# A change to a kernel

A Trainium2 kernel in Tile for eight cores. Each change is traced through the code before it is run; then its result is given, and at the end why.

## The inputs

From the reference program:

~~~python
kernel_name = 'mk_hybrid_d1_jaxref_r8_ef69be'
~~~

The reference program's inputs, by name, type and shape, before any split over the cores:

~~~text
L0_attn_a_hidden_states: bfloat16 [2, 1024, 256]
L0_attn_a_Wq: bfloat16 [256, 256]
L0_attn_a_bq: bfloat16 [256]
L0_attn_a_Wk: bfloat16 [256, 256]
L0_attn_a_bk: bfloat16 [256]
L0_attn_a_Wv: bfloat16 [256, 256]
L0_attn_a_bv: bfloat16 [256]
L0_attn_a_Wo: bfloat16 [256, 256]
L0_attn_a_bo: bfloat16 [256]
L0_attn_b_wq: bfloat16 [256, 256]
L0_attn_b_wk: bfloat16 [256, 64]
L0_attn_b_wv: bfloat16 [256, 64]
L0_attn_b_wo: bfloat16 [256, 256]
L0_ffn_w_gate: bfloat16 [256, 1024]
L0_ffn_w_up: bfloat16 [256, 1024]
L0_ffn_w_down: bfloat16 [1024, 256]
~~~

## The kernel

This version passes the check below.

~~~python
from contextlib import ExitStack, nullcontext
import ml_dtypes
import numpy as np
from concourse import bass, mybir
from concourse.libnrt import (
    PhysicalAddress,
    get_dma_mask_from_physical,
    logical_to_physical_core_id,
)
F32 = mybir.dt.float32
BF16 = mybir.dt.bfloat16
F16 = mybir.dt.float16
I32 = mybir.dt.int32
AF = mybir.ActivationFunctionType
OP = mybir.AluOpType
ENG = mybir.EngineType
P = 128
D = 256
H = 32
HD = 8
EPS = 1e-5
SCALE = 1.0 / float(np.sqrt(8.0))
GROUPS = [list(range(8))]
KVW = 208
def input_shard_spec():
    return {}
def _peer(arm, rank):
    base = arm.logical - arm.logical % 8
    me = int(arm) % 128
    ph = logical_to_physical_core_id(base + rank, arm.node_id_4, trn_type="TRN2") % 128
    return PhysicalAddress.from_phys(ph), get_dma_mask_from_physical(me, ph)
def _split_engines(masks):
    n = 16 // len(masks)
    taken, out = 0, []
    for m in masks:
        free = [e for e in range(16) if (m & ~taken) >> e & 1][:n]
        assert len(free) == n
        s = sum(1 << e for e in free)
        taken |= s
        out.append(s)
    return out, n
def kernel(tc, ins, outs):
    nc = tc.nc
    V, A, G, T, S = nc.vector, nc.scalar, nc.gpsimd, nc.tensor, nc.sync
    x_in = ins["L0_attn_a_hidden_states"]
    out = outs[0]
    bf = ml_dtypes.bfloat16
    j = np.arange(P)[:, None]
    i = np.arange(P)[None, :]
    eye = np.eye(P, dtype=np.float32)
    negd0 = np.where(j < i, -1e10, 0.0).astype(np.float32)
    keep0 = (j >= i).astype(np.float32)
    keep1 = (j < i).astype(np.float32)
    c_tab = nc.inline_tensor(np.concatenate([eye, negd0, keep0, keep1], axis=1).astype(bf), name="ctab")
    c_eyeh = nc.inline_tensor(eye.astype(np.float16), name="eyeh")
    keepw = np.stack([keep1 if (k % 4) > 0 else np.ones_like(keep1) for k in range(8)]).astype(bf)
    c_keepw = nc.inline_tensor(keepw, name="keepw")
    blk = (np.arange(P)[:, None] // HD == np.arange(16)[None, :]).astype(bf)
    c_blk = nc.inline_tensor(blk, name="blk")
    winm = np.zeros((P, 15, P), np.float32)
    winm[:, 7, :] = np.where(i < j, -1e10, 0.0)
    winm[:, 6, :] = np.where(i >= j, -1e10, 0.0)
    c_win = nc.inline_tensor(winm.reshape(P, 15 * P).astype(bf), name="winm")
    jrow = np.tile(np.repeat(3 - np.arange(4), 64), 2).reshape(1, 512)
    c_j = nc.inline_tensor(np.ascontiguousarray(np.broadcast_to(jrow, (P, 512)).astype(np.int32)), name="jtab")
    with ExitStack() as es:
        cp = es.enter_context(tc.sbuf_pool(name="const", bufs=1))
        wp = es.enter_context(tc.sbuf_pool(name="work", bufs=2))
        pp = es.enter_context(tc.sbuf_pool(name="probs", bufs=4))
        ps_s = es.enter_context(tc.psum_pool(name="ps_s", bufs=2))
        ps_m = es.enter_context(tc.psum_pool(name="ps_m", bufs=2))
        ps_pv = es.enter_context(tc.psum_pool(name="ps_pv", bufs=2))
        pid = S.partition_id()
        xt = cp.tile([P, 8, D], BF16, name="xt")
        xrows = x_in[:, :, :].flatten().rearrange("(r f) -> r f", f=D)
        batch_row = (pid // 4) * 1024
        def load_x(s):
            base = ((pid + s) % 4) * 256 + batch_row
            S.dma_start(
                out=xt[:, 2 * s : 2 * s + 2, :],
                in_=xrows[bass.ds(base, 256), :].rearrange("(t p) f -> p t f", p=P),
            )
        def load_w(eng, name, cols):
            t = cp.tile([P, 2, cols], BF16, name="w_" + name)
            eng.dma_start(out=t[:], in_=ins[name].rearrange("(k p) c -> p k c", p=P))
            return t
        def load_col(eng, name):
            t = cp.tile([P, 2], BF16, name="c_" + name)
            with nc.allow_non_contiguous_dma(reason="bias columns"):
                eng.dma_start(out=t[:], in_=ins[name].rearrange("(k p) -> p k", p=P))
            return t
        def load_row(eng, name):
            t = cp.tile([P, D], BF16, name="r_" + name)
            eng.dma_start(out=t[:], in_=ins[name][:].partition_broadcast(P))
            return t
        blkm = cp.tile([P, 16], BF16, name="blkm")
        A.dma_start(out=blkm[:], in_=c_blk[:, :])
        wq = load_w(A, "L0_attn_a_Wq", D)
        own = ((pid) % 4) * 256 + batch_row
        for t in range(2):
            S.dma_start(out=xt[:, t, :], in_=xrows[bass.ds(own + t * P, P), :])
        identh_t = cp.tile([P, P], F16, name="identh")
        S.dma_start(out=identh_t[:], in_=c_eyeh[:, :])
        identh = identh_t[:]
        wk = load_w(S, "L0_attn_a_Wk", D)
        bqc = load_col(S, "L0_attn_a_bq")
        bkc = load_col(S, "L0_attn_a_bk")
        wv = load_w(S, "L0_attn_a_Wv", D)
        bvb = load_row(S, "L0_attn_a_bv")
        load_x(1)
        load_x(2)
        load_x(3)
        xh = cp.tile([64, 4, D], BF16, name="xh")
        S.dma_start(out=xh[:], in_=xrows[bass.ds(pid * 256, 256), :].rearrange("(a p) f -> p a f", p=64))
        bob = load_row(S, "L0_attn_a_bo")
        wg = load_w(S, "L0_ffn_w_gate", 1024)
        wu = load_w(S, "L0_ffn_w_up", 1024)
        wd = cp.tile([P, 2, 4, D], BF16, name="wd")
        S.dma_start(out=wd[:], in_=ins["L0_ffn_w_down"].rearrange("(g p j) c -> p g j c", g=2, p=P))
        jt = cp.tile([P, 512], I32, name="jt")
        S.dma_start(out=jt[:], in_=c_j[:, :])
        wqb0 = load_w(S, "L0_attn_b_wq", D)
        wkb0 = load_w(S, "L0_attn_b_wk", 64)
        wvb = load_w(S, "L0_attn_b_wv", 64)
        ct = cp.tile([P, 4, P], BF16, name="ct")
        S.dma_start(out=ct[:], in_=c_tab[:, :].rearrange("p (a f) -> p a f", a=4))
        ident, nd0, kp0, kp1 = (ct[:, a, :] for a in range(4))
        kpw_t = cp.tile([P, P], BF16, name="kpw_t")
        S.dma_start(out=kpw_t[:], in_=c_keepw[bass.ds(pid, 1), :, :].rearrange("o p f -> (o p) f"))
        woh = cp.tile([P, 2, D], BF16, name="woh")
        wobh = cp.tile([P, 2, D], BF16, name="wobh")
        woa_v = ins["L0_attn_a_Wo"].rearrange("(k i d) n -> i k d n", i=2, d=8)
        wob_v = ins["L0_attn_b_wo"].rearrange("(v c i d) n -> c i v d n", v=8, c=2, i=2)
        for i2 in range(2):
            for c2 in range(2):
                S.dma_start(out=woh[c2 * 64 : c2 * 64 + 64, i2, :], in_=woa_v[i2, c2 * 8 : c2 * 8 + 8])
                S.dma_start(out=wobh[c2 * 64 : c2 * 64 + 64, i2, :], in_=wob_v[c2, i2])
        wz = cp.tile([P, 512], BF16, name="wz")
        V.memset(wz[:], 0.0)
        mhalf = cp.tile([P, 1], F32, name="mhalf")
        G.memset(mhalf[:], -0.5)
        epst = cp.tile([P, 1], F32, name="epst")
        V.memset(epst[:], EPS)
        warm = cp.tile([P, 1], F32, name="warm")
        A.activation(warm[:], epst[:], AF.Sqrt)
        msk = cp.tile([P, 16, 64], BF16, name="msk")
        V.tensor_copy(msk[:], blkm[:].unsqueeze(2).to_broadcast([P, 16, 64]))
        def evac_T(src, n=P, dst=None, tag="xnT"):
            pst = ps_m.tile([P, 2, P], F16, name="ps_t", tag="m")
            for c in range(2):
                newest_T[0] = T.transpose(pst[:, c, :], src[:, c * P : (c + 1) * P], identh)
            if dst is None:
                dst = wp.tile([P, 2, n], F16, name="xT", tag=tag + str(n))[:]
            newest_xT[0] = V.tensor_copy(dst, pst[:, :, 0:n])
            return dst
        xn_pad = [cp.tile([P, D], F16, name="xn_pad%d" % k) for k in range(3)]
        cT_pad = [cp.tile([P, 192], BF16, name="cT_pad%d" % k) for k in range(2)]
        hb_pad = [cp.tile([P, 9 * 64], BF16, name="hb_pad%d" % k) for k in range(2)]
        turn = {"xn": 0, "cT": 0, "hb": 0}
        def padded(kind, tiles):
            turn[kind] += 1
            return tiles[turn[kind] % len(tiles)]
        newest_xn = [None]
        newest_xT = [None]
        newest_aggr = [None]
        newest_T = [None]
        newest_sqrt = [None]
        newest_pow = [None]
        def stats(xa, n):
            st = wp.tile([n, 6], F32, name="st", tag="st")
            V.bn_stats(st[:], xa)
            mv = wp.tile([n, 2], F32, name="mv", tag="mv")
            newest_aggr[0] = V.bn_aggr(mv[:], st[:])
            return mv
        def rstd_pool(mv, n):
            ve = wp.tile([n, 1], F32, name="ve", tag="ve")
            V.tensor_scalar(ve[:], mv[:, 1:2], EPS, None, OP.add)
            r = wp.tile([n, 1], F32, name="r", tag="r")
            newest_pow[0] = G.tensor_tensor(r[:], ve[:], mhalf[0:n, :], OP.pow)
            return r
        def rstd_act(mv, n):
            sd = wp.tile([n, 1], F32, name="sd", tag="sd")
            newest_sqrt[0] = A.activation(sd[:], mv[:, 1:2], AF.Sqrt, bias=epst[0:n])
            r = wp.tile([n, 1], F32, name="ra", tag="ra")
            V.reciprocal(r[:], sd[:])
            return r
        def normed(xa, mv, r, n):
            xn = wp.tile([P, D], F16, name="xn", tag="xn") if n == P else padded("xn", xn_pad)
            newest_xn[0] = V.tensor_scalar(xn[0:n], xa, mv[:, 0:1], r[:], OP.subtract, OP.mult)
            return xn[:]
        KT = [cp.tile([P, 8, P], BF16, name="KT%d" % c) for c in range(2)]
        VA = cp.tile([P, 8, H, 9], BF16, name="VA")
        QB = [[cp.tile([P, 16, P], BF16, name="QB%d%d" % (h, c)) for c in range(2)] for h in range(2)]
        xbo = cp.tile([64, 4, D], F32, name="xbo")
        def expand_q(dst, q, tok, n=16):
            for a in range(0, 16, n):
                ins_ = V.tensor_tensor(dst[:, a : a + n, tok], q[:, tok].unsqueeze(1).to_broadcast([P, n, 64]),
                                       msk[:, a : a + n], OP.mult)
            return ins_
        HALF = (slice(0, 64), slice(64, P))
        def proj_q(t, xnT, c, eng, ps=None):
            psq = (ps or ps_m).tile([P, P], F32, name="psq", tag="s" if ps else "m")
            for kt in range(2):
                T.matmul(psq[:], wq[:, kt, c * P : (c + 1) * P], xnT[:, kt, :], start=kt == 0, stop=kt == 1)
            qs = wp.tile([P, P], BF16, name="qs", tag="qs")
            if eng is A:
                A.activation(qs[:], psq[:], AF.Identity, bias=bqf[:, c : c + 1])
            else:
                V.tensor_scalar(qs[:], psq[:], bqf[:, c : c + 1], None, OP.add)
            return qs
        def proj_k(t, xnT, cs):
            psk = ps_m.tile([P, 2, P], F32, name="psk", tag="m")
            for c in cs:
                for kt in range(2):
                    newest_proj[0] = T.matmul(psk[:, c, :], wk[:, kt, c * P : (c + 1) * P], xnT[:, kt, :],
                             start=kt == 0, stop=kt == 1)
            for c in cs:
                V.tensor_scalar(KT[c][:, t, :], psk[:, c, :], bkf[:, c : c + 1], None, OP.add)
        def proj_v(t, xnT):
            psv = ps_m.tile([P, D], F32, name="psv", tag="m")
            for kt in range(2):
                newest_proj[0] = T.matmul(psv[:], xnT[:, kt, :], wv[:, kt, :], start=kt == 0, stop=kt == 1)
            newest_v[0] = V.tensor_tensor(VA[:, t, :, 0:8], psv[:].rearrange("p (h d) -> p h d", d=8),
                            bvb[:].rearrange("p (h d) -> p h d", d=8), OP.add)
        newest_proj = [None]
        newest_v = [None]
        bqf = cp.tile([P, 2], F32, name="bqf")
        bkf = cp.tile([P, 2], F32, name="bkf")
        newest = [None]
        newest_cT = [None]
        newest_c = [None]
        newest_pv = [None]
        late = [None]
        def scores(u):
            sp = ps_s.tile([P, 1024], F32, name="sp", tag="s")
            neg = u["neg"]
            for b in range(2):
                q = u["q"](b)
                dst = sp[:, b * 512 : b * 512 + 512]
                if len(q.shape) == 3:
                    qdst = dst.rearrange("p (h t) -> p h t", h=q.shape[1])
                else:
                    qdst = dst.rearrange("p (v h t) -> p v h t", v=q.shape[1], h=q.shape[2])
                newest[0] = T.matmul(qdst, u["kt"], q, start=True, stop=neg is None)
                if neg is not None:
                    T.matmul(dst.rearrange("p (h t) -> p h t", t=64), ident,
                             neg.unsqueeze(1).to_broadcast([P, 8, 64]), start=False, stop=True)
            u["pr"] = pp.tile([P, 1024], BF16, name="pr", tag="p")
            A.activation(u["pr"][:], sp[:], AF.Exp, scale=SCALE)
            if u["keep"] is not None:
                pr3 = u["pr"][:].rearrange("p (h t) -> p h t", t=64)
                V.tensor_tensor(pr3, pr3, u["keep"].unsqueeze(1).to_broadcast([P, 16, 64]), OP.mult)
        def weigh(u):
            for k in range(8):
                newest_pv[0] = T.matmul(u["out"](k), u["pr"][:, k * P : (k + 1) * P], u["v"](k),
                         start=u["first"] and k == 0, stop=u["last"], skip_group_check=True)
        def keep_warm(n):
            wps = ps_pv.tile([P, 512], F32, name="warm_ps", tag="pv")
            with tc.issue_after(newest[0].ins):
                for _ in range(n):
                    newest[0] = T.matmul(wps[:], ident, QB[0][0][:, 0:4, :].rearrange("p h t -> p (h t)"),
                                         start=True, stop=True)
        pending = []
        chains = []
        near_end = [False]
        def advance():
            room = 420
            for ch in list(chains):
                if ch not in chains or (near_end[0] and ch["urgent"] != "late"):
                    continue
                ch["wait"] -= 1
                if ch["wait"] <= 0 and (ch["cost"] <= room or ch["urgent"]):
                    room -= ch["cost"]
                    with tc.issue_after(newest[0].ins):
                        step = next(ch["gen"], None)
                    if step is None:
                        chains.remove(ch)
                    else:
                        ch["wait"], ch["cost"] = step
        def finish(*names):
            while any(not names or ch["name"] in names for ch in chains):
                for ch in chains[::-1]:
                    if ch in chains and next(ch["gen"], None) is None:
                        chains.remove(ch)
        lock = [None]
        def hold(me):
            while lock[0] is not None and lock[0] is not me:
                yield 1, 0
            lock[0] = me
        def push(u, lag=2):
            if u is not None:
                scores(u)
                pending.append(u)
            while len(pending) > (lag if u is not None else 0):
                w = pending.pop(0)
                weigh(w)
                if w["after"] is not None:
                    name, gen, urgent = w["after"]()
                    chains.append(dict(name=name, gen=gen(urgent), urgent=urgent, cost=0, wait=0))
            if u is not None:
                advance()
            else:
                last = chains.pop()["gen"]
                ch = chains.pop()
                while ch["wait"] < 50:
                    ch["wait"], ch["cost"] = next(ch["gen"])
                late[0] = ch["gen"]
                with tc.high_priority():
                    newest[0] = newest_pv[0]
                    keep_warm(3)
                    next(last)
                    next(last)
                    newest[0] = newest_c[0]
                    keep_warm(2)
                    with tc.issue_after(newest_cT[0].ins):
                        next(late[0])
                    next(last)
                    with tc.issue_after(newest_xn[0].ins), tc.issue_after(newest[0].ins):
                        finish()
                    keep_warm(5)
                    for _ in last:
                        pass
        rl_all = cp.tile([P, 8, 16], F32, name="rl_all")
        def attn_out(n, parts, w, xres):
            rl = rl_all[:, n, :]
            cx = wp.tile([P, 16, 8], BF16, name="cxh", tag="cxh")
            for sl, pv in parts:
                V.reciprocal(rl[sl, :], pv[:, :, 8])
            for sl, pv in parts:
                V.tensor_tensor(cx[sl], pv[:, :, 0:8], rl[sl, :].unsqueeze(2).to_broadcast([pv.shape[0], 16, 8]), OP.mult)
            yield 2, 70
            pst = ps_m.tile([P, P], BF16, name="ps_c", tag="m")
            newest_c[0] = T.transpose(pst[:], cx[:].rearrange("p h d -> p (h d)"), ident)
            cT = padded("cT", cT_pad)
            newest_cT[0] = V.tensor_copy(cT[:, 0:P], pst[:])
            yield 1, 260
            pso = ps_m.tile([P, D], F32, name="pso", tag="m")
            for i2 in range(2):
                newest[0] = T.matmul(pso[:], cT[:, i2 * 64 : i2 * 64 + P], w[:, i2, :], start=i2 == 0, stop=i2 == 1)
            x1 = wp.tile([64, D], F32, name="x1", tag="x1", bufs=4)
            V.tensor_tensor(x1[:], pso[0:64], xres, OP.add)
            return x1
        def ln_T(x1, dst=None, final=False):
            mv = stats(x1, 64)
            r = rstd_act(mv, 64) if final else rstd_pool(mv, 64)
            if not final:
                yield 1, 0
            xn = normed(x1, mv, r, 64)
            yield 4 if final else 3, 130
            return evac_T(xn, 64, dst)
        def send_flag(after):
            flat = rl_all[:].rearrange("p a b -> p (a b)")
            cl = cp.tile([P, P], F32, name="flag_cl")
            G.tensor_scalar(cl[:], flat, 1e-30, 1e25, OP.max, OP.min)
            eq = cp.tile([P, P], BF16, name="flag_eq")
            V.tensor_tensor(eq[:], cl[:], flat, OP.is_equal)
            cnt = ps_pv.tile([P, P], F32, name="flag_cnt", tag="pv")
            T.matmul(cnt[:], ones[:], eq[:], start=True, stop=True)
            junk = cp.tile([1, P], F32, name="flag_junk")
            sm = cp.tile([1, 1], F32, name="flag_sum")
            with tc.issue_after(after.ins):
                A.activation(junk[:], cnt[0:1, :], AF.Identity, accum_out=sm[:])
            A.activation(flag[:], sm[:].to_broadcast([1, 32]), AF.Copy, scale=-1.0, bias=float(P * P))
            to_rank0(flag[:], flags[:])
        bad = cp.tile([1, 1], I32, name="bad")
        def count_flags():
            tot = cp.tile([1, 4], F32, name="tot")
            G.tensor_tensor(tot[:], flags[:, 0:4, 0], flags[:, 4:8, 0], OP.add)
            G.tensor_tensor(tot[:, 0:2], tot[:, 0:2], tot[:, 2:4], OP.add)
            G.tensor_tensor(tot[:, 0:1], tot[:, 0:1], tot[:, 1:2], OP.add)
            G.tensor_copy(bad[:], tot[:, 0:1])
        wg4 = wg[:].rearrange("p k (g q j) -> p k g j q", g=2, j=4)
        wu4 = wu[:].rearrange("p k (g q j) -> p k g j q", g=2, j=4)
        def final_ffn(x1, hT, dst):
            with tc.issue_after(newest_xT[0].ins):
                next(late[0])
            gu = [[ps_m.tile([P, 4, 64], F32, name=n, tag="m")[:] for n in ("pg", "pu")]]
            gu.append([ps_s.tile([P, 4, 64], F32, name=n, tag="s")[:] for n in ("pg", "pu")])
            shape = dict(ga=4, hh=4, ke=4, mx=2, mn=2, lo=3)
            tiles = {n: wp.tile([P, 2, w, 64], I32 if n == "ke" else F32, name=n, tag=n) for n, w in shape.items()}
            both = wp.tile([P, 2, 2, 4, 64], BF16, name="th", tag="th")
            sets = []
            for g in range(2):
                for dst_ps, w4 in zip(gu[g], (wg4, wu4)):
                    for jj in range(4):
                        for kt in range(2):
                            newest[0] = T.matmul(dst_ps[:, jj, :], w4[:, kt, g, jj, :], hT[:, kt, :],
                                                 start=kt == 0, stop=kt == 1)
                sets.append({n: t[:, g] for n, t in tiles.items()})
                sets[g].update(hb=both[:, 0, g], mk=both[:, 1, g], kf=tiles["ke"][:, g].bitcast(F32))
            hb = padded("hb", hb_pad)
            steps = (
                lambda g, s: A.activation(s["ga"], gu[g][0], AF.Silu),
                lambda g, s: V.tensor_tensor(s["hh"], s["ga"], gu[g][1], OP.mult),
                lambda g, s: V.scalar_tensor_tensor(s["ke"], s["hh"].bitcast(I32), 0x7FFFFFFC,
                                                    jt[:, 0:256].rearrange("p (j q) -> p j q", j=4),
                                                    OP.bitwise_and, OP.bitwise_or),
                lambda g, s: A.activation(s["hb"], s["hh"], AF.Copy),
                lambda g, s: V.tensor_tensor(s["mx"], s["kf"][:, 0:2], s["kf"][:, 2:4], OP.max),
                lambda g, s: V.tensor_tensor(s["mn"], s["kf"][:, 0:2], s["kf"][:, 2:4], OP.min),
                lambda g, s: V.tensor_tensor(s["lo"][:, 0], s["mx"][:, 0], s["mx"][:, 1], OP.min),
                lambda g, s: V.tensor_tensor(s["lo"][:, 1], s["mn"][:, 0], s["mn"][:, 1], OP.max),
                lambda g, s: V.tensor_tensor(s["lo"][:, 2], s["lo"][:, 0], s["lo"][:, 1], OP.max),
                lambda g, s: V.tensor_tensor(s["mk"], s["kf"], s["lo"][:, 2].unsqueeze(1).to_broadcast([P, 4, 64]),
                                             OP.is_ge),
                lambda g, s: V.tensor_tensor(hb[:, (1 - g) * 256 : (2 - g) * 256].rearrange("p (j q) -> p j q", j=4),
                                             s["hb"], s["mk"], OP.mult),
            )
            order = ((0, 0), (0, 1), (1, 0), (2, 0), (3, 0), (1, 1), (4, 0), (5, 0), (2, 1), (3, 1), (6, 0), (7, 0),
                     (4, 1), (5, 1), (8, 0), (6, 1), (9, 0), (7, 1), (10, 0), (8, 1), (9, 1), (10, 1))
            prev = None
            for n, g in order:
                if n == 0:
                    silu = steps[n](g, sets[g])
                elif n == 3:
                    steps[n](g, sets[g])
                else:
                    with tc.issue_after(prev.ins) if prev is not None else nullcontext():
                        prev = steps[n](g, sets[g])
                if (n, g) == (1, 0):
                    send_flag(silu)
                    with tc.issue_after(newest[0].ins):
                        for _ in late[0]:
                            pass
                if (n, g) == (3, 1):
                    count_flags()
                    keep_warm(6)
            pd = ps_m.tile([P, D], F32, name="pd", tag="m")
            for g in range(2):
                for jj in range(4):
                    m = g * 4 + jj
                    o = (1 - g) * 256 + jj * 64
                    T.matmul(pd[:], hb[:, o : o + P], wd[:, g, jj, :], start=m == 0, stop=m == 7)
            lock[0] = None
            V.tensor_tensor(dst, pd[0:64], x1, OP.add)
        def ffn(x1, dst, final=False, urgent=False):
            hT = yield from ln_T(x1, final=final)
            yield from hold(hT)
            if final:
                final_ffn(x1, hT, dst)
                return
            pg = ps_m.tile([P, 2, 4, 64], F32, name="pg", tag="m")
            pu = ps_m.tile([P, 2, 4, 64], F32, name="pu", tag="m")
            fl = lambda t: t[:].rearrange("p g j q -> p (g j q)")
            new = lambda name, dt=F32: wp.tile([P, 2, 4, 64], dt, name=name, tag=name)
            ga = new("ga")
            for dst_ps, w4 in ((pg, wg4), (pu, wu4)):
                for g in range(2):
                    if not urgent or (dst_ps is pg and g == 0):
                        yield 1, 260
                    for jj in range(4):
                        for kt in range(2):
                            T.matmul(dst_ps[:, g, jj, :], w4[:, kt, g, jj, :], hT[:, kt, :],
                                          start=kt == 0, stop=kt == 1)
                if dst_ps is pg:
                    th = new("th")
                    A.activation(fl(th), fl(pg), AF.Tanh, scale=0.5)
                    V.scalar_tensor_tensor(fl(ga), fl(th), 1.0, fl(pg), OP.add, OP.mult)
            lock[0] = None
            hh = new("hh")
            V.tensor_tensor(fl(hh), fl(ga), fl(pu), OP.mult)
            ke = new("ke", I32)
            V.scalar_tensor_tensor(fl(ke), fl(hh).bitcast(I32), 0x7FFFFFFC, jt[:], OP.bitwise_and, OP.bitwise_or)
            kf = ke[:].bitcast(F32)
            mx = wp.tile([P, 2, 2, 64], F32, name="mx", tag="mx")
            V.tensor_tensor(mx[:], kf[:, :, 0:2, :], kf[:, :, 2:4, :], OP.max)
            mn = wp.tile([P, 2, 2, 64], F32, name="mn", tag="mn")
            V.tensor_tensor(mn[:], kf[:, :, 0:2, :], kf[:, :, 2:4, :], OP.min)
            lo = wp.tile([P, 3, 2, 64], F32, name="lo", tag="lo")
            V.tensor_tensor(lo[:, 0], mx[:, :, 0, :], mx[:, :, 1, :], OP.min)
            V.tensor_tensor(lo[:, 1], mn[:, :, 0, :], mn[:, :, 1, :], OP.max)
            V.tensor_tensor(lo[:, 2], lo[:, 0], lo[:, 1], OP.max)
            if urgent == "late":
                yield 99, 0
            mk = new("mk")
            V.tensor_tensor(mk[:], kf, lo[:, 2].unsqueeze(2).to_broadcast([P, 2, 4, 64]), OP.is_ge)
            if urgent == "late":
                yield 99, 0
            hb = padded("hb", hb_pad)
            V.tensor_tensor(hb[:, 0:512], fl(hh), fl(mk), OP.mult)
            if urgent == "late":
                yield 99, 0
                pd = ps_pv.tile([P, D], F32, name="pd", tag="pv")
                for m in range(8):
                    newest[0] = T.matmul(pd[:], hb[:, m * 64 : m * 64 + P], wd[:, m // 4, m % 4, :],
                                         start=m == 0, stop=m == 7)
                y = wp.tile([64, D], F32, name="x1", tag="x1", bufs=4)
                A.activation(y[:], pd[0:64], AF.Copy, scale=0.5)
                G.tensor_tensor(dst, y[:], x1, OP.add)
                return
            yield 6, 0
            yield from hold(hT)
            pd = ps_m.tile([P, D], F32, name="pd", tag="m")
            for m in range(8):
                if m % 2 == 0 and m > 0 and not urgent:
                    yield 1, 260
                mm = T.matmul(pd[:], hb[:, m * 64 : m * 64 + P], wd[:, m // 4, m % 4, :], start=m == 0, stop=m == 7)
            if late[0] is not None:
                newest[0] = mm
            lock[0] = None
            if late[0] is not None:
                y = wp.tile([64, D], F32, name="x1", tag="x1", bufs=4)
                with tc.issue_after(newest_sqrt[0].ins):
                    A.activation(y[:], pd[0:64], AF.Copy, scale=0.5)
                G.tensor_tensor(dst, y[:], x1, OP.add)
            else:
                V.scalar_tensor_tensor(dst, pd[0:64], 0.5, x1, OP.mult, OP.add)
        wps0 = ps_pv.tile([P, 512], F32, name="warm_ps", tag="pv")
        warm_mm = [None]
        def warm_up(n):
            with tc.issue_after(warm_mm[0].ins) if warm_mm[0] is not None else nullcontext():
                for _ in range(n):
                    warm_mm[0] = T.matmul(wps0[:], wz[:, 0:P], wz[:], start=True, stop=True)
        warm_up(10)
        mv0 = stats(xt[:, 0, :], P)
        r0 = rstd_act(mv0, P)
        xn0 = normed(xt[:, 0, :], mv0, r0, P)
        with tc.issue_after(newest_sqrt[0].ins):
            A.activation(warm[:], epst[:], AF.Exp)
        with tc.issue_after(newest_aggr[0].ins):
            mv1 = stats(xt[:, 1, :], P)
        r1 = rstd_pool(mv1, P)
        V.tensor_copy(bqf[:], bqc[:])
        V.tensor_copy(bkf[:], bkc[:])
        with tc.issue_after(warm_mm[0].ins):
            xT0 = evac_T(xn0, P)
        with tc.issue_after(newest_xT[0].ins):
            xn1 = normed(xt[:, 1, :], mv1, r1, P)
        warm_mm[0] = newest_T[0]
        warm_up(2)
        dve = newest_xn[0]
        qs0, psk0 = [], []
        for c in range(2):
            with tc.issue_after(warm_mm[0].ins):
                qs0.append(proj_q(0, xT0, c, A, ps_s if c else None))
                psk0.append((ps_s if c else ps_m).tile([P, P], F32, name="psk0", tag="s" if c else "m"))
                for kt in range(2):
                    warm_mm[0] = T.matmul(psk0[c][:], wk[:, kt, c * P : (c + 1) * P], xT0[:, kt, :],
                                          start=kt == 0, stop=kt == 1)
            if c == 0:
                with tc.issue_after(dve.ins):
                    dve = V.tensor_scalar(KT[c][:, 0, :], psk0[c][:], bkf[:, c : c + 1], None, OP.add)
            else:
                A.activation(KT[c][:, 0, :], psk0[c][:], AF.Identity, bias=bkf[:, c : c + 1])
            with tc.issue_after(dve.ins):
                dve = expand_q(QB[0][c], qs0[c], HALF[0], 8)
        warm_up(3)
        newest[0] = warm_mm[0]
        V.memset(VA[:, 0, :, 8:9], 1.0)
        V.memset(VA[:, 1:8, :, 8:9], 1.0)
        tile_T = {}
        order = {}
        def prep(t):
            if t == 1:
                xn = xn1
            else:
                mv = stats(xt[:, t, :], P)
                r = rstd_pool(mv, P)
                xn = normed(xt[:, t, :], mv, r, P)
            xT = evac_T(xn, P, tag="xnT1" if t == 1 else "xnT")
            tile_T[t] = xT
            mms = [newest_T[0]]
            proj_k(t, xT, (0, 1))
            mms.append(newest_proj[0])
            proj_v(t, xT)
            order[t] = mms
        wqb = cp.tile([P, 2, 2, P], BF16, name="wqb")
        wkb = cp.tile([P, 2, P], BF16, name="wkb")
        kv_own = [cp.tile([P, KVW], BF16, name="kv_own%d" % h) for h in range(2)]
        kv_in = [cp.tile([P, 3, KVW], BF16, name="kv_in%d" % h) for h in range(2)]
        x2 = cp.tile([64, 4, D], F32, name="x2")
        XT2 = [cp.tile([P, 2, P], F16, name="XT2_%d" % h) for h in range(2)]
        QB2 = [[cp.tile([P, 16, P], BF16, name="QC%d%d" % (h, c)) for c in range(2)] for h in range(2)]
        gath = [cp.tile([64, 8, D], BF16, name="gath%d" % k) for k in range(4)]
        flag = cp.tile([1, 32], F32, name="flag")
        flags = cp.tile([1, 8, 32], F32, name="flags")
        ones = cp.tile([P, P], BF16, name="ones")
        def prep_rest():
            for h in range(2):
                G.memset(kv_own[h][:], 1.0)
            for k in range(3):
                G.memset(xn_pad[k][64:P, :], 0.0)
            for k in range(2):
                G.memset(cT_pad[k][:, P:], 0.0)
                G.memset(hb_pad[k][:, 512:], 0.0)
            with tc.issue_after(newest_pow[0].ins):
                for k in range(4):
                    G.tensor_tensor(xbo[:, k, :], xh[:, k, :], bob[0:64, :], OP.add)
                for kt in range(2):
                    for t in range(2):
                        G.tensor_copy(
                            wqb[:, kt, t, :].rearrange("p (i v d) -> p i v d", i=2, d=8),
                            wqb0[:, kt, :].rearrange("p (v t i d) -> p t i v d", t=2, i=2, d=8)[:, t],
                        )
                for u in range(2):
                    G.tensor_copy(wkb[:, :, u * 64 : u * 64 + 64], wkb0[:])
                for gt in gath:
                    G.memset(gt[:], 0.0)
            G.memset(flags[:], 0.0)
            G.memset(ones[:], 1.0)
        def exchange_kv(h):
            with tc.collective(replica_groups=GROUPS, shared_outs=[kv_in[h][:]], sems=1, alternate_barrier_sems=True) as cc:
                for arm in tc.SwitchCoreId([ENG.Pool], n=128):
                    me = arm.logical % 8
                    b, r = me // 4, me % 4
                    peers = [(s, _peer(arm, b * 4 + (r - s) % 4)) for s in (1, 2, 3)]
                    masks, n = _split_engines([m for _, (_, m) in peers])
                    cc.remote_dma_fused([
                        bass.RemoteDMATransfer(
                            dma_engine_mask=mk, srcs=[kv_own[h][:]],
                            dsts=[bass.Dst(kv_in[h][:, s - 1, :], rid=pa.rid, pnc=pa.pnc, write_sem=cc.sems[0].sem)],
                            alu_op=bass.HOSTGEN_ALU_COPY,
                        )
                        for (s, (pa, _)), mk in zip(peers, masks)
                    ])
                cc.wait_inc(cc.sems[0], 3 * n, acquire=[kv_in[h][:]])
        def to_rank0(src, dst):
            with tc.collective(replica_groups=GROUPS, shared_outs=[dst], sems=1, alternate_barrier_sems=True) as cc:
                for arm in tc.SwitchCoreId([ENG.Pool], n=128):
                    me = arm.logical % 8
                    pa, mask = _peer(arm, 0)
                    cc.remote_dma_fused([
                        bass.RemoteDMATransfer(
                            dma_engine_mask=mask, srcs=[src],
                            dsts=[bass.Dst(dst[:, me, :], rid=pa.rid, pnc=pa.pnc, write_sem=cc.sems[0].sem)],
                            alu_op=bass.HOSTGEN_ALU_COPY,
                        )
                    ])
                    if me == 0:
                        base = arm.logical - me
                        n = 0
                        for rr in range(8):
                            phs = logical_to_physical_core_id(base + rr, arm.node_id_4, trn_type="TRN2") % 128
                            n += bin(get_dma_mask_from_physical(phs, int(arm) % 128)).count("1")
                        cc.wait_inc(cc.sems[0], n, acquire=[dst])
        def send_out(h, src):
            to_rank0(src, gath[h][:])
            ov = out[:, :, :].flatten().rearrange("(k p f) -> p k f", k=8, p=256)
            S.dma_start(out=ov[h * 64 : h * 64 + 64], in_=gath[h][:])
        def kv_b(h):
            xT = XT2[h]
            ps = ps_m.tile([P, 512], F32, name="pskv", tag="m")
            for kt in range(2):
                T.matmul(ps[:, 0:P], wkb[:, kt, :], xT[:, kt, :], start=kt == 0, stop=kt == 1)
            for kt in range(2):
                T.matmul(ps[:, P : P + 64], xT[:, kt, :], wvb[:, kt, :], start=kt == 0, stop=kt == 1)
            V.tensor_copy(kv_own[h][:, 0:P], ps[:, 0:P])
            V.tensor_copy(kv_own[h][:, P : P + 72].rearrange("p (v e) -> p v e", e=9)[:, :, 0:8],
                          ps[:, P : P + 64].rearrange("p (v d) -> p v d", d=8))
            exchange_kv(h)
        def q_b(k):
            h, tok = k // 2, HALF[k % 2]
            psq = ps_m.tile([P, 2, 64], F32, name="psq2", tag="m")
            for c in range(2):
                for kt in range(2):
                    T.matmul(psq[:, c, :], wqb[:, kt, c, :], XT2[h][:, kt, tok], start=kt == 0, stop=kt == 1)
            qs = wp.tile([P, 2, 64], BF16, name="qs2", tag="qs2")
            V.tensor_copy(qs[:], psq[:])
            for c in range(2):
                V.tensor_tensor(QB2[h][c][:, :, tok], qs[:, c, :].unsqueeze(1).to_broadcast([P, 16, 64]), msk[:], OP.mult)
        def units_a(k, t, pv):
            h, tok = k // 2, HALF[k % 2]
            for c in range(2):
                yield dict(
                    q=lambda b, c=c: QB[h][c][:, b * 8 : b * 8 + 8, tok],
                    kt=KT[c][:, t, :],
                    v=lambda j, c=c: VA[:, t, c * 16 + 2 * j : c * 16 + 2 * j + 2, :].rearrange("p h e -> p (h e)"),
                    out=lambda j, c=c: pv[:, c * 8 + j, :],
                    first=t == 0 and c == 0, last=t == 7, neg=None, keep=None,
                    after=(lambda: (("a", k), lambda urgent: after_a(k, pv, urgent), k == 3)) if t == 7 and c == 1 else None,
                )
        def after_a(k, pv, urgent):
            h, tok = k // 2, HALF[k % 2]
            x1 = yield from attn_out(k, [(HALF[0], pv[0:64, :, 0:9]), (HALF[1], pv[64:P, :, 9:18])], woh, xbo[:, k, :])
            yield from ffn(x1[:], x2[:, k, :], urgent=urgent)
            yield from ln_T(x2[:, k, :], XT2[h][:, :, tok])
            if k % 2 == 1:
                yield 1, 200
                finish(("a", k - 1))
                kv_b(h)
            yield 1, 130
            q_b(k)
        def new_pv():
            return ps_pv.tile([P, 16, 18], F32, name="pv", tag="pv")
        pva = [new_pv(), new_pv()]
        def push_after(u, *mms):
            with ExitStack() as st:
                for m in mms:
                    st.enter_context(tc.issue_after(m.ins))
                push(u)
        for t in range(4):
            if t > 0:
                prep(t + 2)
            for k in range(2):
                for c, u in enumerate(units_a(k, t, pva[k])):
                    mms = []
                    if t == 0 and k == 0 and c == 0:
                        mms = [newest[0]]
                    if t > 0 and k == 1:
                        mms = [order[t + 1][c]]
                    push_after(u, *mms)
                    if t == 0 and c == 1 - k:
                        if k == 0:
                            with tc.issue_after(dve.ins):
                                dve = expand_q(QB[0][0], qs0[0], HALF[1])
                            with tc.issue_after(dve.ins), tc.issue_after(newest[0].ins):
                                proj_v(0, xT0)
                            with tc.issue_after(newest_v[0].ins):
                                dve = expand_q(QB[0][1], qs0[1], HALF[1])
                        else:
                            with tc.issue_after(dve.ins), tc.issue_after(newest[0].ins):
                                prep(1)
                                prep(2)
        prep(6)
        prep(7)
        prep_rest()
        for k in range(2):
            if k == 1:
                for c in range(2):
                    qs1 = proj_q(1, tile_T[1], c, V)
                    expand_q(QB[1][c], qs1, HALF[0])
                    expand_q(QB[1][c], qs1, HALF[1])
            for t in range(4, 8):
                for c, u in enumerate(units_a(k, t, pva[k])):
                    mms = []
                    if k == 0 and t < 7 and t > 3:
                        mms = [order[t + 1][c]]
                    push_after(u, *mms)
        for k in range(2, 4):
            pv = new_pv()
            for t in range(8):
                for u in units_a(k, t, pv):
                    push(u)
        pvb = [ps_pv.tile([P, 2, 16, 9], F32, name="pvb%d" % h, tag="pv") for h in range(2)]
        def units_b(k, kh, slot, first, last):
            h, tok = k // 2, HALF[k % 2]
            src = kv_own[kh][:] if slot == 0 else kv_in[kh][:, slot - 1, :]
            va = src[:, P : P + 72].rearrange("p (v e) -> p v e", e=9)
            keep = None
            if slot == 0 and kh <= h:
                keep = (kp0 if kh == h else kp1)[:, tok]
            elif slot == 3 and h == 0 and kh == 1:
                keep = kpw_t[:, tok]
            neg = None
            for c in range(2):
                qv = QB2[h][c][:].rearrange("p (i v) t -> p v i t", i=2)
                yield dict(
                    q=lambda b, qv=qv: qv[:, b * 4 : b * 4 + 4, :, tok],
                    kt=src[:, 0:P], v=lambda j: va[:, j, :],
                    out=lambda j, c=c: pvb[h][:, k % 2, c * 8 + j, :],
                    first=first and c == 0, last=last, neg=neg, keep=keep,
                    after=(lambda: (("b", k), lambda urgent: after_b(k, urgent), "late" if k == 2 else False)) if last and c == 1 else None,
                )
        def after_b(k, urgent):
            x3 = yield from attn_out(4 + k, [(slice(0, P), pvb[k // 2][:, k % 2])], wobh, x2[:, k, :])
            ob = wp.tile([64, D], BF16, name="ob", tag="ob")
            yield from ffn(x3[:], ob[:], final=k == 3, urgent=urgent)
            send_out(k, ob[:])
        started = set()
        for k, kh in ((0, 0), (1, 0), (2, 0), (0, 1), (1, 1), (2, 1), (3, 0), (3, 1)):
            for n, slot in enumerate((1, 2, 3, 0) if kh == 0 else (0, 1, 2, 3)):
                finish(("a", k), ("a", 0), ("a", 1))
                if kh == 1:
                    finish(("a", 2), ("a", 3))
                for c, u in enumerate(units_b(k, kh, slot, k // 2 not in started, kh == 1 and n == 3)):
                    near_end[0] = k == 3 and kh == 1 and 2 * n + c > 4
                    push(u)
                started.add(k // 2)
        push(None)
        nbad = nc.values_load(bad[0:1, 0:1], min_val=0, max_val=8 * P * P)
        def run(gen):
            try:
                while True:
                    next(gen)
            except StopIteration as e:
                return e.value
        late[0] = None
        with tc.If(nbad > 0, preferred_fallthrough_block=False):
            kts = cp.tile([P, 2, 1024], BF16, name="f_kts")
            qts = cp.tile([P, 2, 1024], BF16, name="f_qts")
            vas = cp.tile([P, 8, D], BF16, name="f_vas")
            x2f = cp.tile([64, 16, D], F32, name="f_x2")
            xf = cp.tile([P, D], BF16, name="f_x")
            xfh = cp.tile([64, 2, D], BF16, name="f_xh")
            xbf = cp.tile([64, 2, D], F32, name="f_xb")
            qe = cp.tile([P, 16, P], BF16, name="f_qe")
            ssb = cp.tile([P, 1024], F32, name="f_s")
            pf = cp.tile([P, 1024], BF16, name="f_p")
            pT = cp.tile([P, 8, P], BF16, name="f_pT")
            mxf = cp.tile([P, 1], F32, name="f_mx")
            lsum = cp.tile([P, H], F32, name="f_l")
            cxf = cp.tile([P, H, 8], BF16, name="f_cx")
            cTf = cp.tile([P, 2, P], BF16, name="f_cT")
            obf = cp.tile([64, D], BF16, name="f_ob")
            xTf = cp.tile([P, 2, P], F16, name="f_xT")
            win = cp.tile([P, 15 * P], BF16, name="f_win")
            S.dma_start(out=win[:], in_=c_win[:, :])
            wof = load_w(S, "L0_attn_a_Wo", D)
            wobf = load_w(S, "L0_attn_b_wo", D)
            def safe_rows(t, n_chunk, kt, v, head, masked, w, res):
                pvf = ps_pv.tile([P, H, 8], F32, name="f_pv", tag="pv")
                for c in range(2):
                    for u in range(2):
                        V.tensor_tensor(qe[:, :, HALF[u]],
                                        qts[:, c, bass.ds(t * P + u * 64, 64)].unsqueeze(1).to_broadcast([P, 16, 64]),
                                        msk[:], OP.mult)
                    for p in range(16):
                        h = head(16 * c + p)
                        sp = ps_s.tile([P, 1024], F32, name="f_sp", tag="s")
                        for b in range(2):
                            T.matmul(sp[:, b * 512 : b * 512 + 512], qe[:, p, :],
                                     kts[:, kt(c), b * 512 : b * 512 + 512], start=True, stop=True)
                        if masked:
                            V.tensor_tensor(ssb[:], sp[:], win[:, bass.ds((7 - t) * P, 1024)], OP.add)
                        else:
                            V.tensor_copy(ssb[:], sp[:])
                        V.tensor_reduce(mxf[:], ssb[:], mybir.AxisListType.X, OP.max)
                        V.tensor_scalar(mxf[:], mxf[:], -SCALE, None, OP.mult)
                        A.activation(pf[:], ssb[:], AF.Exp, bias=mxf[:], scale=SCALE, accum_out=lsum[:, h : h + 1])
                        pst = ps_m.tile([P, 8, P], BF16, name="f_pst", tag="m")
                        for kk in range(8):
                            T.transpose(pst[:, kk, :], pf[:, kk * P : (kk + 1) * P], ident)
                        V.tensor_copy(pT[:], pst[:])
                        for kk in range(8):
                            T.matmul(pvf[:, h, :], pT[:, kk, :], v(kk, h), start=kk == 0, stop=kk == 7)
                V.reciprocal(lsum[:], lsum[:])
                V.tensor_tensor(cxf[:], pvf[:], lsum[:].unsqueeze(2).to_broadcast([P, H, 8]), OP.mult)
                psc = ps_m.tile([P, 2, P], BF16, name="f_psc", tag="m")
                for c in range(2):
                    T.transpose(psc[:, c, :], cxf[:].rearrange("p h d -> p (h d)")[:, c * P : (c + 1) * P], ident)
                V.tensor_copy(cTf[:], psc[:])
                outs_ = []
                for a in range(2):
                    pso = ps_m.tile([64, D], F32, name="f_pso", tag="m")
                    for kk in range(2):
                        T.matmul(pso[:], cTf[:, kk, HALF[a]], w[:, kk, :], start=kk == 0, stop=kk == 1)
                    x1 = wp.tile([64, D], F32, name="x1", tag="x1", bufs=4)
                    V.tensor_tensor(x1[:], pso[:], res(a), OP.add)
                    outs_.append(x1)
                return outs_
            def store_proj(t, dst, wt, bias, n_c):
                for c in range(n_c):
                    psq = ps_m.tile([P, P], F32, name="f_psq", tag="m")
                    for kk in range(2):
                        T.matmul(psq[:], wt(kk, c), xTf[:, kk, :], start=kk == 0, stop=kk == 1)
                    d = dst[:, c, bass.ds(t * P, P)]
                    if bias is None:
                        V.tensor_copy(d, psq[:])
                    else:
                        V.tensor_scalar(d, psq[:], bias[:, c : c + 1], None, OP.add)
            with tc.For_i(0, 2, 1) as b:
                with tc.For_i(0, 8, 1) as t:
                    S.dma_start(out=xf[:], in_=xrows[bass.ds(b * 1024 + t * P, P), :])
                    mv = stats(xf[:], P)
                    r = rstd_pool(mv, P)
                    evac_T(normed(xf[:], mv, r, P), P, xTf[:])
                    store_proj(t, qts, lambda kk, c: wq[:, kk, c * P : (c + 1) * P], bqf, 2)
                    store_proj(t, kts, lambda kk, c: wk[:, kk, c * P : (c + 1) * P], bkf, 2)
                    psv = ps_m.tile([P, D], F32, name="f_psv", tag="m")
                    for kk in range(2):
                        T.matmul(psv[:], xTf[:, kk, :], wv[:, kk, :], start=kk == 0, stop=kk == 1)
                    V.tensor_tensor(vas[:, bass.ds(t, 1), :].rearrange("p o f -> p (o f)"), psv[:], bvb[:], OP.add)
                with tc.For_i(0, 8, 1) as t:
                    S.dma_start(out=xfh[:], in_=xrows[bass.ds(b * 1024 + t * P, P), :].rearrange("(a p) f -> p a f", p=64))
                    for a in range(2):
                        V.tensor_tensor(xbf[:, a, :], xfh[:, a, :], bob[0:64, :], OP.add)
                    x1s = safe_rows(t, 2, lambda c: c, lambda kk, h: vas[:, kk, h * 8 : h * 8 + 8], lambda q: q, False,
                                    wof, lambda a: xbf[:, a, :])
                    for a in range(2):
                        run(ffn(x1s[a][:], x2f[:, bass.ds(2 * t + a, 1), :].rearrange("p o f -> p (o f)")))
                with tc.For_i(0, 8, 1) as t:
                    for a in range(2):
                        run(ln_T(x2f[:, bass.ds(2 * t + a, 1), :].rearrange("p o f -> p (o f)"), xTf[:, :, HALF[a]]))
                    store_proj(t, qts, lambda kk, c: wqb[:, kk, c, :], None, 2)
                    store_proj(t, kts, lambda kk, c: wkb[:, kk, :], None, 1)
                    psv = ps_m.tile([P, 64], F32, name="f_psv", tag="m")
                    for kk in range(2):
                        T.matmul(psv[:], xTf[:, kk, :], wvb[:, kk, :], start=kk == 0, stop=kk == 1)
                    V.tensor_copy(vas[:, bass.ds(t, 1), 0:64].rearrange("p o f -> p (o f)"), psv[:])
                with tc.For_i(0, 8, 1) as t:
                    x1s = safe_rows(t, 2, lambda c: 0, lambda kk, h: vas[:, kk, (h // 4) * 8 : (h // 4) * 8 + 8],
                                    lambda q: 4 * (q % 8) + 2 * (q // 16) + (q % 16) // 8, True, wobf,
                                    lambda a: x2f[:, bass.ds(2 * t + a, 1), :].rearrange("p o f -> p (o f)"))
                    for a in range(2):
                        run(ffn(x1s[a][:], obf[:]))
                        S.dma_start(out=out[:, :, :].flatten().rearrange("(r f) -> r f", f=D)[
                            bass.ds(b * 1024 + t * P + a * 64, 64), :], in_=obf[:])
~~~

## The check

Each version is built for the chip and then run in the instruction-level simulator with its race detector on. The run must end, and the outputs must be finite and agree with the reference within bounds. A version can fail by a data race, a semaphore race, a deadlock, NaN or inf, wrong values, a read of memory that it has not written, or a refusal by the build. The simulator fills memory that was never written with NaN and refuses most reads of bytes that still belong to an earlier tile. Tile gives a tile its slot at its first write; tiles of one tag take their slots in the order in which the code first writes them, while other ready work may be reordered; a deadlock over slots is found when the kernel is built.

## Change 1, to the kernel above

~~~diff
--- before.py
+++ after.py
@@ -562,8 +562,10 @@
             mms = [newest_T[0]]
             proj_k(t, xT, (0, 1))
             mms.append(newest_proj[0])
-            proj_v(t, xT)
             order[t] = mms
+        def values(t):
+            with tc.issue_after(newest[0].ins):
+                proj_v(t, tile_T[t])
         wqb = cp.tile([P, 2, 2, P], BF16, name="wqb")
         wkb = cp.tile([P, 2, P], BF16, name="wkb")
         kv_own = [cp.tile([P, KVW], BF16, name="kv_own%d" % h) for h in range(2)]
@@ -699,6 +701,8 @@
                     if t > 0 and k == 1:
                         mms = [order[t + 1][c]]
                     push_after(u, *mms)
+                    if t > 0 and k == 0 and c == 0:
+                        values(t)
                     if t == 0 and c == 1 - k:
                         if k == 0:
                             with tc.issue_after(dve.ins):
@@ -726,6 +730,8 @@
                     if k == 0 and t < 7 and t > 3:
                         mms = [order[t + 1][c]]
                     push_after(u, *mms)
+                    if k == 0 and c == 0:
+                        values(t)
         for k in range(2, 4):
             pv = new_pv()
             for t in range(8):
~~~

### Trace

1. The diff, hunk by hunk.
   - Hunk 1 removes `proj_v(t, xT)` from `prep`. It adds `values(t)`, which calls `proj_v(t, tile_T[t])` under `issue_after(newest[0].ins)`. Touched: PSUM tag "m" (`psv`), SBUF tag "xnT128" (or "xnT1128"), and `VA[:, t]`.
   - Hunk 2 calls `values(t)` in the first loop, for t = 1..3, after the push of k = 0, c = 0.
   - Hunk 3 calls it in the second loop, for t = 4..7, after the push of k = 0, c = 0.

2. Is every `VA` tile written before it is read? Tile 0 keeps its own `proj_v(0, xT0)`, tiles 1..3 come from hunk 2, and tiles 4..7 from hunk 3, so none is missing. The reader is `weigh`, which `push` runs with `lag=2`. Unit (k=0, t, c=0) is weighed two pushes after its scores, while `values(t)` is written straight after its own push. The write therefore precedes the read in code order, and Tile orders the pair. The ones column still comes from the two `V.memset` lines. This place closes.

3. Operands of the moved call: `xnT[:, kt, :]` is F16 in SBUF, [128, 128], and `psv` is 256 fp32, or 1 KiB, inside one bank. They are the same operands as before. `tile_T[t]` is set in `prep(t)`, which for each t comes before `values(t)`: prep(1) and prep(2) at t = 0, prep(t+2) at t = 1..3, prep(6) and prep(7) before the second loop. The name resolves.

4. How long must each `xT` now live? `evac_T` takes `wp.tile(..., tag=tag + str(n))`, and `wp` has `bufs=2`. Tile 1 has its own tag, "xnT1128". Tag "xnT128" carries, in order, xT0, T2, T3, T4, T5, T6, T7. The calls `ln_T` makes pass n = 64 and use "xnT64", so they do not enter here.

5. First trips. xT0 takes one slot and T2 the other. At t = 1, `prep(3)` writes T3 and needs xT0 released. Readers of xT0 are `proj_q(0, ...)`, the psk0 matmuls and `proj_v(0, xT0)`, all earlier in the code. T3 gets that slot. Then `values(1)` reads tile 1, which has its own tag, so t = 1 closes.

6. Middle trip, t = 2. The code order is `prep(4)`, then the push of (k=0, t=2, c=0), then `values(2)`. `prep(4)` writes T4, the fourth tile of "xnT128", while T2 and T3 hold both slots. T2 is still to be read by `values(2)`, and T3 by `values(3)` at t = 3. A tile's release depends on all its accessors, so `V.tensor_copy(dst, pst[:, :, 0:n])` for T4 waits for the `proj_v(2)` matmuls.

7. Can the scheduler simply bring `values(2)` forward past that wait? Its `issue_after` edge names the scores of (0, 2, 0), which need KT tile 2 from `prep(2)`, already available, and those scores use tag "s". Nothing there depends on T4.

8. The PSUM tag is the remaining link. `psv` for tile 2 is of `ps_m`, tag "m", and so are the tiles of `prep(4)`: `ps_t` first, then `psk` in `proj_k`. Tiles of one tag are first written in code order: ps_t(4), psk(4), psv(2). The first write of psk(4) is a matmul with `xnT` = T4 as its moving operand, so it needs T4 written. T4 needs T2 released, T2's release needs the psv(2) matmuls, and psv(2) must first be written after psk(4). The cycle is T4 → T2 release → psv(2) → psk(4) → T4.

9. Was the cycle absent before? Formerly `proj_v(2)` stood in `prep(2)`, before `prep(3)` and `prep(4)`, so T2's last reader preceded T4 in tag "m". The move alone makes it. The same shape recurs at `prep(5)` with T3, and at `prep(6)` and `prep(7)`; prep(7) needs T5, whose `values(5)` is in the second loop.

10. Could the outcome instead be a stale read of T2? T4 receives its slot only after release, so the overwrite cannot come first. No race arises from the move, because the accesses are tracked and the slot wait precedes them.

11. Weighing: the coverage of `VA`, the operands and the lag all hold. The slot cycle at t = 2 follows on every schedule, since neither held slot of "xnT128" can be freed. Forecast: the build finds a deadlock over slots at T4.

Verdict before the run: it deadlocks (chance of passing: 4 in 100).

### Result

The version deadlocked.

~~~text
concourse.bass_interp.DeadlockException: Deadlock detected!
Tile xT_454 (needed by I-455, InstTensorCopy from kernel.py::154) is waiting for a slot of tag 'xnT128' of pool 'work' (bufs=2); all of that tag's slots are held by xT_341, xT_376.
Tile xn_627 (needed by I-628, InstTensorScalarPtr from kernel.py::189) is waiting for a slot of tag 'xn' (without tag= or offset=, a tile's tag is its name) of pool 'work' (bufs=2); all of that tag's slots are held by xn_527, xn_605.
Tile pr_544 (needed by I-545, InstActivation from kernel.py::249) is waiting for a slot of tag 'p' of pool 'probs' (bufs=4); all of that tag's slots are held by pr_466, pr_483, pr_496, pr_509.
Tile sp_571 (needed by I-572, InstMatmult from kernel.py::244) is waiting for a slot of tag 's' of pool 'ps_s' (bufs=2); all of that tag's slots are held by sp_541, sp_558.
If the tiles on a line above must be live at the same time, raise bufs= for their tag or give some of them another tag.
Core 0, ins I-457, InstMatmult from kernel.py::215 deadlocked waiting for instruction I-455, InstTensorCopy from kernel.py::154 to complete in instruction I-457
Core 0, ins I-458, InstMatmult from kernel.py::215 deadlocked waiting for instruction I-455, InstTensorCopy from kernel.py::154 to complete in instruction I-458
Core 0, ins I-458, InstMatmult from kernel.py::215 deadlocked waiting for instruction I-457, InstMatmult from kernel.py::215 to start in instruction I-458
Core 0, ins I-459, InstMatmult from kernel.py::215 deadlocked waiting for instruction I-458, InstMatmult from kernel.py::215 to start in instruction I-459
Core 0, ins I-461, InstTensorScalarPtr from kernel.py::218 deadlocked waiting for instruction I-460, InstMatmult from kernel.py::215 to complete in instruction I-461
Core 0, ins I-461, InstTensorScalarPtr from kernel.py::218 deadlocked waiting for instruction I-458, InstMatmult from /o
~~~

## Trying a fix

Steps 6 and 8 found it: xT_454 is T4, held off tag 'xnT128' (bufs=2) by xT_341 and xT_376, T2 and T3. At prep(7), T4 to T7 all await use, so four slots are needed; tile 1's tag needs one.

~~~diff
--- before.py
+++ after.py
@@ -151,5 +151,6 @@
                 newest_T[0] = T.transpose(pst[:, c, :], src[:, c * P : (c + 1) * P], identh)
             if dst is None:
-                dst = wp.tile([P, 2, n], F16, name="xT", tag=tag + str(n))[:]
+                dst = wp.tile([P, 2, n], F16, name="xT", tag=tag + str(n),
+                              bufs={"xnT128": 4, "xnT1128": 1}.get(tag + str(n), 2))[:]
             newest_xT[0] = V.tensor_copy(dst, pst[:, :, 0:n])
             return dst
~~~

With four slots T5 takes xT0's, T6 takes T2's after values(2), and T7 takes T3's after values(3). Every release then precedes its claimant in code, which also frees 'm'. The new risk is space: two more slots of 512 bytes, less one returned by tile 1's tag, add 512 bytes per partition. By count the pools already hold about 207 of roughly 208 KiB, so the addition is narrow but should fit. Chance of passing: 86 in 100.

The patched version passed the check.

The run confirms that four slots for "xnT128" and one for "xnT1128" are enough and that the added space fits. It does not confirm the count of about 207 KiB, and the patched version was not run on a chip. The patch cures the fault for the check. It gives up 512 bytes per partition and no part of the change. Another place to mend, not run, is moving `prep(7)` behind `values(4)`, with three slots.

## Why change 1 failed

The deciding rule, that tiles of one tag are first written in code order, is in the check's text. It closes the circle because `psv` shares tag "m" with `psk`, a link that the message's slot lines do not show. The original kernel was protected by `proj_v` inside `prep`, which put the last reader of each of T2 to T6 before the next `prep`; the last reader of xT0, `proj_v(0, xT0)`, stands before `prep(1)` in both versions.

On a chip. The build stops while the instructions are being ordered, so no program exists and nothing reaches a chip.

The trace in hindsight. The forecast was right. Step 8 decided it: it joined the slot wait to the order in tag "m".

One detail in step 4 is false: of the calls `ln_T` makes, it says 'use "xnT64"'. `after_a` passes `XT2[h][:, :, tok]` as `dst`, and the fallback's direct `ln_T` calls pass a slice of `xTf`, so those calls allocate no `xT`. Only the calls from `ffn` use "xnT64". The tag order that the step derived still holds.

The recurrences in step 9 at `prep(5)`, `prep(6)` and `prep(7)` were not run on their own. The patched version passed with all of them in place, so four slots remove them too.

To carry over. When a tile's last reader is moved later in a software pipeline, count the tiles of its tag live until that reader, and check whether the reader's own output tile queues, in another tag, behind a tile whose first write waits for that slot.
